# A change to a kernel

A Trainium2 kernel in raw Bass. Each change is traced through the code before it is run; then its result is given, and at the end why.

## The inputs

The reference program's inputs, by name, type and shape:

~~~text
x: float32 [8, 64, 512]
ctx_768: float32 [8, 1601, 384]
L0_xattn_Wq: float32 [512, 512]
L0_xattn_bq: float32 [512]
L0_xattn_Wk: float32 [384, 512]
L0_xattn_bk: float32 [512]
L0_xattn_Wv: float32 [384, 512]
L0_xattn_bv: float32 [512]
L0_xattn_Wo: float32 [512, 512]
L0_xattn_bo: float32 [512]
L0_attn_Wq: float32 [512, 512]
L0_attn_Wkv: float32 [512, 128]
L0_attn_Wk: float32 [128, 512]
L0_attn_Wv: float32 [128, 0]
L0_attn_Wo: float32 [512, 512]
L0_attn_q_g: float32 [32]
L0_attn_k_g: float32 [32]
L0_ffn_router_w: float32 [512, 8]
L0_ffn_router_b: float32 [8]
L0_ffn_w1: float32 [8, 512, 2048]
L0_ffn_b1: float32 [8, 2048]
L0_ffn_w2: float32 [8, 2048, 512]
L0_ffn_b2: float32 [8, 512]
~~~

## The kernel

This version passes the check below. Parts that the changes do not touch are left out, as marked.

~~~python
from contextlib import ExitStack
import concourse.bass as bass
from concourse import mybir
ALU = mybir.AluOpType
ACT = mybir.ActivationFunctionType
AX = mybir.AxisListType
F32 = mybir.dt.float32
F32R = mybir.dt.float32r
U32 = mybir.dt.uint32
I32 = mybir.dt.int32
P = 128
BANK = 512
LN_EPS = 1e-5
def kernel_body(nc, x, ctx_t, wq, bq_t, wk, bk_t, wv, bv_t, wo, bo, router_w, router_b,
                                w1, b1_t, w2, b2, out):
    B, NQ, D = x.shape
    DC, NK = ctx_t.shape[1:]
    T = B * NQ
    TT = T // P
    KD = D // P
    KC = DC // P
    HEADS, HD = 16, D // 16
    HPG = P // HD
    GROUPS = HEADS // HPG
    STEPS = HEADS // 2
    SCALE = float(HD) ** -0.5
    E, _, HID = w1.shape
    KT = (NK + P - 1) // P
    KLAST = NK - (KT - 1) * P
    CHUNK_TILES = [3, 3, 3, 4]
    CHUNKS = len(CHUNK_TILES)
    TILE0 = [sum(CHUNK_TILES[:c]) for c in range(CHUNKS)]
    KEY0 = [P * t for t in TILE0]
    KEYS = [min(NK, KEY0[c] + P * CHUNK_TILES[c]) - KEY0[c] for c in range(CHUNKS)]
    KEYS_EVEN = [n + n % 2 for n in KEYS]
    NKE = NK + NK % 2
    NK_PAD = -(-NK // 16) * 16
    KEYS_PAD = -(-max(KEYS_EVEN) // 16) * 16
    HALF = P // 2
    assert sum(CHUNK_TILES) == KT and max(KEYS_EVEN) <= BANK and T == BANK and D == BANK
    FULL = CHUNKS - 1
    assert len(set(KEYS[:FULL])) == 1
    UNITS = [2 + n for n in CHUNK_TILES]
    UNIT0 = [sum(UNITS[:c]) for c in range(CHUNKS)]
    HALF_UNITS = sum(UNITS)
    BATCH_UNITS = 2 * HALF_UNITS
    PROJ_BANKS = 3
    assert HALF_UNITS % PROJ_BANKS == 0
    HG = HID // (4 * P)
    HT = HID // P
    TOP_K = 2
    REST = P // 4
    BLOCK = P + REST
    ROWS = (P, REST)
    BT = len(ROWS)
    MOST = -(-T // BLOCK)
    assert TT == D // P
    MAX_BLOCKS = (TOP_K * T + (E - 1) * (BLOCK - 1)) // BLOCK + 1
    TABLE = MAX_BLOCKS + 1
    q_dram = nc.dram_tensor("q_scratch", (D, T), F32, kind="Internal").ap()
    xn_dram = nc.dram_tensor("xn_scratch", (T, D), F32, kind="Internal").ap()
# ... lines 62 to 65 left out
    with ExitStack() as stack:
        def sb(name, shape, dt, where=stack):
            return where.enter_context(nc.sbuf_tensor(name, shape, dt))
        def sem(name):
            return stack.enter_context(nc.semaphore(name))
        ps = stack.enter_context(nc.psum_tensor("ps", [P, 8, BANK], F32))
        SCORE_BANK, PROJ_BANK, PV_BANK = 0, 4, 7
# ... lines 73 to 99 left out
        LOW = 4 * (2 * KT * D + STEPS * NKE + 2 * KT * P + NK_PAD + 2 * STEPS * P + STEPS * NQ)
        used = [0]
        def place(name, shape, dt, where):
            n = 4
            for m in shape[1:]:
                n *= m
            used[0] += n
            return sb(name, shape, dt, where)
        def pad_to(n, name, where):
            assert used[0] <= n, (name, used[0], n)
            if used[0] < n:
                place(name, [P, (n - used[0]) // 4], F32, where)
        attn = ExitStack()
        v_mix = place("v_mix", [P, KT, STEPS, 2, HALF], F32R, attn)
        k_mix = place("k_mix", [P, STEPS, NKE], F32R, attn)
        pt_mix = place("pt_mix", [P, KT, 2, P], F32R, attn)
        probs = place("probs", [P, NK_PAD], F32, attn)
        qbd_hi = place("qbd_hi", [P, STEPS, P], F32R, attn)
        qbd_lo = place("qbd_lo", [P, STEPS, P], F32R, attn)
        q_both = place("q_both", [P, STEPS, NQ], F32, attn)
# ... lines 120 to 140 left out
        moe, used[0] = ExitStack(), 0
        w_raw = [None, place("w_raw1", [P, 2, 4, BANK], F32, moe)]
        w_hi = [place("w_hi0", [P, 2, 4, BANK], F32R, moe)]
        w_lo = [place("w_lo0", [P, 2, 4, BANK], F32R, moe)]
        h_part = place("h_part", [P, 2, BLOCK], F32, moe)
        h_sum = place("h_sum", [P, 4, BLOCK], F32, moe)
        h_mix = place("h_mix", [P, 4, 2, BLOCK], F32R, moe)
        stage2, at = ExitStack(), used[0]
        assert used[0] >= 4 * 2 * KT * D and used[0] + 4 * 2 * KD * T <= 4 * (2 * KT * D + STEPS // 2 * NKE)
        ot_hi = place("ot_hi", [P, KD, T], F32R, stage2)
        ot_lo = place("ot_lo", [P, KD, T], F32R, stage2)
        stage2.close()
        used[0] = at
        w_hi.append(place("w_hi1", [P, 2, 4, BANK], F32R, moe))
        w_lo.append(place("w_lo1", [P, 2, 4, BANK], F32R, moe))
        xn = place("xn", [P, TT, D], F32, moe)
        xt_hi = place("xt_hi", [P, KD, T], F32R, moe)
# ... lines 158 to 163 left out
        acc = place("acc", [P, TT, D], F32, moe)
        w_raw[0] = place("w_raw0", [P, 2, 4, BANK], F32, moe)
        bo_bc = place("bo_bc", [P, D], F32, moe)
        stage2, at = ExitStack(), used[0]
        wo_raw = place("wo_raw", [P, KD, D], F32, stage2)
        wo_hi = place("wo_hi", [P, KD, D], F32R, stage2)
        wo_lo = place("wo_lo", [P, KD, D], F32R, stage2)
        stage2.close()
# ... lines 172 to 181 left out
        before = place("before", [P, P], F32, moe)
# ... lines 183 to 215 left out
        PAD = E // 2
# ... lines 217 to 241 left out
        ctx_high, ctx_split = sem("ctx_high"), sem("ctx_split")
        proj_ready, proj_high, proj_split = sem("proj_ready"), sem("proj_high"), sem("proj_split")
        scores_ready, part_max, negmax_ready = sem("scores_ready"), sem("part_max"), sem("negmax_ready")
        exp_done, total_ready, rinv_ready, diag_ready = sem("exp_done"), sem("total_ready"), sem("rinv_ready"), sem("diag_ready")
# ... lines 246 to 268 left out
        def job_no(b, s):
            return CHUNKS + STEPS * b + s
        KEY_UNITS = [0, 1]
        def unit_no(b, s, k):
            return HALF_UNITS + BATCH_UNITS * b + HALF_UNITS * (s // CHUNKS) + UNIT0[s % CHUNKS] + k
        def key_units_done(b, g):
            return BATCH_UNITS * b + HALF_UNITS * (g // 2) + UNIT0[CHUNKS - 1] + KEY_UNITS[g % 2] + 1
        def frees(b, s):
            return 1 + (STEPS + 1) * b + s
        def value_units_done(b, s):
            return BATCH_UNITS * b + HALF_UNITS * (s // CHUNKS + 1)
        PIECES = 2
        PIECE = 4 // PIECES
        LAST_UNITS = BATCH_UNITS * B
        TILES_BEFORE = 3
        assert TILES_BEFORE * P <= (B - 1) * NQ and TT == TILES_BEFORE + 1
        EARLY = 3
        def units_of(s):
            half, c = (1 - s // CHUNKS) if s >= 0 else 0, s % CHUNKS
            units = [("values", TILE0[c] + i, half) for i in range(CHUNK_TILES[c])]
            for i in range(2):
                units.insert(KEY_UNITS[i], ("keys", 2 * half + i, c))
            return units
        def first_queries(quad, copy):
            to = (quad + 2 * copy) % HPG
            return (slice(HD * quad, HD * (quad + 1)), slice(HD * to, HD * (to + 1)), slice(quad // 2, STEPS, 2),
                    slice(NQ * (quad % 2), NQ * (quad % 2 + 1)))
        def x1_bank(t):
            return PROJ_BANK + t if t < TILES_BEFORE else t - TILES_BEFORE
        def hidden_bank(c):
            return 6 + c % 2
        HIDDEN_AHEAD = 2
        FOUND = slice(480, 480 + 4 * BT)
        def rows_of(t):
            return P if t < KT - 1 else KLAST
        def rows_moved_by(b):
            return 64 * b + 64
        def y_taken_by(b):
            return 1 + b
        def pieces_done(b, group, piece):
            return PIECES * (HG * b + group) + piece + 1
        def piece_of(piece):
            return slice(PIECE * piece, PIECE * (piece + 1))
        def three_pass(pe, acc_ap, a_hi, a_lo, b_hi, b_lo, start, stop):
            pe.matmul(acc_ap, a_hi, b_hi, start=start, stop=False)
            pe.matmul(acc_ap, a_hi, b_lo, start=False, stop=False)
            return pe.matmul(acc_ap, a_lo, b_hi, start=False, stop=stop)
        block = stack.enter_context(nc.Block())
        @block.sync
        def _(sp):
            def load_ctx(b, c, slot):
                n = KEYS[c]
                sp.dma_start(ctx_raw[slot][:, :, 0:n],
                             ctx_view[b, :, :, KEY0[c]:KEY0[c] + n] if isinstance(b, int) else
                             ctx_view[bass.ds(b, 1), :, :, KEY0[c]:KEY0[c] + n].rearrange("o p c n -> (o p) c n")
                             ).then_inc(ctx_loaded[slot], 16)
            def load_queries(b):
                for half in range(2):
                    sp.dma_start(q_both[half * HALF:(half + 1) * HALF],
                                 q_dram.rearrange("(s p) t -> p s t", p=HALF)[:, :, bass.ds(b * NQ, NQ)]
                                 ).then_inc(q_loaded, 16)
# ... lines 330 to 348 left out
            def batch(b, last):
                for s in range(STEPS):
                    if s == 0 and not last:
                        sp.wait_ge(qbd_ready, GROUPS * (b + 1))
                        load_queries(b + 1)
                    if not (last and s + 2 >= CHUNKS):
                        sp.wait_ge(ctx_split, job_no(b, s) + 1)
                        nb = b if s + 2 < CHUNKS or s + 2 >= STEPS else b + 1
                        if s + 2 >= STEPS:
                            nb = b + 1
                        load_ctx(nb, (s + 2) % CHUNKS, s % 2)
            with sp.Fori(0, B - 1) as b:
                batch(b, False)
            batch(B - 1, True)
            sp.wait_ge(proj_split, LAST_UNITS)
            sp.dma_start(wo_raw[:], wo.rearrange("(k p) n -> p k n", p=P)).then_inc(wo_loaded, 16)
            sp.dma_start(acc[:], x_rows).then_inc(x1_loaded, 16)
# ... lines 366 to 372 left out
            def load_w1(e, g, slot):
                cols = slice(g * BANK, (g + 1) * BANK)
                src = w1_view[e, :, :, cols] if isinstance(e, int) else \
                    w1_view[bass.ds(e, 1), :, :, cols].rearrange("o p k h -> (o p) k h")
                sp.dma_start(w_raw[slot][:, 0], src).then_inc(w1_loaded[slot], 16)
            def load_w2(e, g, slot):
                src = w2_view[e, g] if isinstance(e, int) else \
                    w2_view[bass.ds(e, 1), g].rearrange("o p j d -> (o p) j d")
                sp.dma_start(w_raw[slot][:, 1], src).then_inc(w2_loaded[slot], 16)
# ... lines 382 to 402 left out
        def _(pool):
            nc.gpsimd.memset(ident[:], 0.0).then_inc(zeroed, 1)
            nc.gpsimd.memset(qbd_hi[:].bitcast(F32), 0.0).then_inc(zeroed, 1)
            nc.gpsimd.memset(qbd_lo[:].bitcast(F32), 0.0).then_inc(zeroed, 1)
            nc.gpsimd.memset(no_query[:], 0.0).then_inc(zeroed, 1)
# ... lines 408 to 415 left out
            def make_norm_tables():
                for h in range(2):
                    nc.gpsimd.memset(head_of[h * HALF:(h + 1) * HALF, h:h + 1], 1.0).then_inc(tables_ready, 1)
                    pool.wait_ge(tables_ready, 2 * h + 1)
                    nc.gpsimd.affine_select(out=fold[:], in_=fold[:], compare_op=ALU.not_equal, fill=1.0, base=-h * NQ,
                                            pattern=[[-1, NQ]], channel_multiplier=1).then_inc(tables_ready, 1)
                    pool.wait_ge(tables_ready, 2 * h + 2)
                nc.gpsimd.affine_select(out=pick[:], in_=pick[:], compare_op=ALU.not_equal, fill=1.0, base=0,
                                        pattern=[[-2, GROUPS], [-1, 2], [-STEPS, 2], [0, HD]],
                                        channel_multiplier=1).then_inc(tables_ready, 1)
            def split_ctx(job_plus_1, c, loaded, free=None):
                slot, n = c % 2, KEYS_EVEN[c]
                pool.wait_ge(ctx_loaded[slot], loaded)
                if free is not None:
                    pool.wait_ge(proj_ready, free)
                nc.gpsimd.tensor_tensor(ctx_hi[slot][:, :, 0:n], ctx_raw[slot][:, :, 0:n],
                                        no_query[:].rearrange("p (o i) -> p o i", o=1).broadcast_to([P, KC, n]),
                                        ALU.add).then_inc(ctx_high, 1)
                pool.wait_ge(ctx_high, job_plus_1)
                nc.gpsimd.tensor_tensor(ctx_lo[slot][:, :, 0:n], ctx_raw[slot][:, :, 0:n],
                                        ctx_hi[slot][:, :, 0:n].bitcast(F32), ALU.subtract).then_inc(ctx_split, 1)
            def place_queries(b, g):
                for half in range(2):
                    for quad in range(HPG):
                        rows, cols = slice(HD * quad, HD * (quad + 1)), slice(NQ * (quad % 2), NQ * (quad % 2 + 1))
                        pairs = slice(2 * g, 2 * g + 2)
                        if half == 0:
                            last = nc.gpsimd.tensor_tensor(qbd_hi[rows, pairs, cols], q_both[rows, pairs, :],
                                                           no_query[rows, :].rearrange("p (o i) -> p o i", o=1
                                                                                       ).broadcast_to([HD, 2, NQ]),
                                                           ALU.add)
                        else:
                            last = nc.gpsimd.tensor_tensor(qbd_lo[rows, pairs, cols], q_both[rows, pairs, :],
                                                           qbd_hi[rows, pairs, cols].bitcast(F32), ALU.subtract)
                    if half == 0:
                        last.then_inc(qbd_high, 1)
# ... lines 452 to 459 left out
            def batch(b, last):
                for s in range(STEPS):
                    if not (last and s + 1 >= CHUNKS):
                        split_ctx(job_no(b, s + 1) + 1, (s + 1) % CHUNKS,
                                  16 * (CHUNKS // 2 + 1 + (STEPS // 2) * b + (s + 1) // 2), unit_no(b, s, 0))
                    if s % 2 == 1 and not last:
                        pool.wait_ge(scores_ready, CHUNKS * (STEPS * b + s + 1))
                        pool.wait_ge(ctx_split, job_no(b, s + 1) + 1)
                        if s == 1:
                            pool.wait_ge(q_loaded, 32 * (b + 1))
                        place_queries(b + 1, s // 2)
            with pool.Fori(0, B - 1) as b:
                batch(b, False)
            batch(B - 1, True)
            early = slice(0, TILES_BEFORE * P)
            pool.wait_ge(ot_high, GROUPS)
# ... lines 476 to 481 left out
            pool.wait_ge(wo_high, 1)
            nc.gpsimd.tensor_tensor(wo_lo[:], wo_raw[:], wo_hi[:].bitcast(F32), ALU.subtract).then_inc(wo_split, 1)
            pool.wait_ge(x1_loaded, 16)
            pool.wait_ge(bo_loaded, 16)
# ... lines 486 to 489 left out
            nc.gpsimd.iota(expert_no[:], pattern=[[1, E]], base=0, channel_multiplier=0,
                           allow_small_or_imprecise_dtypes=True).then_inc(numbers_ready, 1)
            nc.gpsimd.tensor_copy(rw_hi[:], rw_raw[:]).then_inc(rw_high, 1)
            pool.wait_ge(rw_high, 1)
            nc.gpsimd.tensor_tensor(rw_lo[:], rw_raw[:], rw_hi[:].bitcast(F32), ALU.subtract).then_inc(rw_split, 1)
            nc.gpsimd.iota(slot_no[:], pattern=[[1, BLOCK]], base=0, channel_multiplier=0,
                           allow_small_or_imprecise_dtypes=True).then_inc(numbers_ready, 1)
            nc.gpsimd.iota(block_no[:], pattern=[[1, TABLE]], base=0, channel_multiplier=0,
                           allow_small_or_imprecise_dtypes=True).then_inc(numbers_ready, 1)
            nc.gpsimd.affine_select(out=before[:], in_=ones[:], compare_op=ALU.is_gt, fill=0.0, base=0,
                                    pattern=[[1, P]], channel_multiplier=-1).then_inc(numbers_ready, 1)
            nc.gpsimd.iota(token_no[:], pattern=[[P, TT]], base=0, channel_multiplier=1,
                           allow_small_or_imprecise_dtypes=True).then_inc(numbers_ready, 1)
            nc.gpsimd.iota(from_end[:], pattern=[[P, TT]], base=1 - T, channel_multiplier=1,
                           allow_small_or_imprecise_dtypes=True).then_inc(numbers_ready, 1)
            nc.gpsimd.memset(gate_next[:], 0.0).then_inc(rows_cleared, 1)
            nc.gpsimd.memset(idx_next[:].bitcast(F32), 0.0).then_inc(rows_cleared, 1)
# ... lines 507 to 510 left out
            def gather_rows(b, moved=None):
                pool.wait_ge(xn_stored, 16)
                pool.wait_ge(idx_ready, b + 1)
                if moved is not None:
                    pool.reg_add(moved, moved, 32)
                for u in range(BT):
                    nc.gpsimd.indirect_dma_start(xg_raw[0:ROWS[u], u, :], None, xn_dram,
                                                 bass.IndirectOffsetOnAxis(idx_next[0:ROWS[u], u:u + 1], 0),
                                                 bounds_check=T - 1).then_inc(rows_moved, 16)
            def add_rows(b, moved, all_moved):
                pool.wait_ge(sums_stored, 16)
                pool.wait_ge(gate_set, b + 1)
                pool.wait_ge(rows_moved, moved)
                for u in range(BT):
                    pool.wait_ge(y_taken[u], y_taken_by(b + 1))
                    if u == 0:
                        pool.reg_add(all_moved, all_moved, 64)
                    else:
                        pool.reg_add(moved, moved, 32)
                    nc.gpsimd.indirect_dma_start(out_flat, bass.IndirectOffsetOnAxis(idx_cur[0:ROWS[u], u:u + 1], 0),
                                                 y_gated[0:ROWS[u], u, :], None, bounds_check=T - 1, compute_op=ALU.add).then_inc(rows_moved, 16)
# ... lines 532 to 548 left out
        def _(act):
            def warm(fn, i):
                nc.scalar.activation(warmed[:, i:i + 1], ones[:, 0:1], fn)
# ... lines 552 to 558 left out
            for k in range(KD):
                act.wait_ge(xt_ready, k + 1)
                nc.scalar.copy(xt0_hi[:, k, :], ps[:, k, :]).then_inc(xt_high, 1)
            def proj_high_part(unit, n, bank):
                kind, a, c = unit
                act.wait_ge(proj_ready, n + 1)
                if kind == "keys":
                    m = KEYS_EVEN[c]
                    for i in range(2):
                        rows = slice(i * HALF, (i + 1) * HALF)
                        last = nc.scalar.activation(k_mix[rows, 2 * a + i, KEY0[c]:KEY0[c] + m], ps[rows, bank, 0:m],
                                                    ACT.Identity, bias=bk_sb[rows, a:a + 1])
                    last.then_inc(proj_high, 1)
                else:
                    r, w, pairs = rows_of(a), D // 2, slice(c * STEPS // 2, (c + 1) * STEPS // 2)
                    nc.scalar.copy(v_mix[0:r, a, pairs, 0, :], ps[0:r, bank, 0:w].rearrange("p (s c) -> p s c", c=HALF)
                                   ).then_inc(proj_high, 1)
            def job_high(b, s, ks):
                for k in ks:
                    n = UNIT0[s % CHUNKS] + k
                    bank = PROJ_BANK + (n % PROJ_BANKS)
                    proj_high_part(units_of(s if b is not None else CHUNKS + s)[k],
                                   unit_no(b, s, k) if b is not None else n, bank)
            act.wait_ge(wkv_loaded, 32)
            nc.scalar.copy(wk_hi[:], wkv_raw[:, 0]).then_inc(wkv_high, 1)
            nc.scalar.copy(wv_hi[:], wkv_raw[:, 1]).then_inc(wkv_high, 1)
            act.wait_ge(bias_loaded, 48)
            for c in range(CHUNKS):
                job_high(None, c, range(UNITS[c]))
                if c == 0:
# ... lines 589 to 591 left out
                    for copy in range(2):
                        for quad in range(HPG):
                            src, to, pairs, cols = first_queries(quad, copy)
                            last = nc.scalar.copy(qbd_hi[to, pairs, cols], q_out[src, :, 0:NQ])
                    last.then_inc(qbd_high, GROUPS)
            def context_high(cols):
                for g in range(GROUPS):
                    nc.scalar.activation(ot_hi[:, g, cols], ot_raw[:, g, cols], ACT.Identity,
                                         bias=bv_sb[:, g:g + 1]).then_inc(ot_high, 1)
            def step(b, s, before, last=False):
                act.wait_ge(negmax_ready, STEPS * b + s + 1)
                w = KEY0[FULL]
                nc.scalar.activation(probs[:, 0:w].rearrange("p (c k) -> p c k", c=FULL),
                                     ps[:, SCORE_BANK:SCORE_BANK + FULL, 0:KEYS[0]], ACT.Exp,
                                     bias=negmax[:, 0:1], accum_out=rowsum[:, 0:1]).then_inc(exp_done, 1)
                nc.scalar.activation(probs[:, w:NK], ps[:, SCORE_BANK + FULL, 0:KEYS[FULL]], ACT.Exp,
                                     bias=negmax[:, 0:1], accum_out=rowsum[:, 1:2]).then_inc(exp_done, 1)
                has_job = not (last and s >= CHUNKS)
                if has_job:
                    job_high(b, s, range(EARLY))
                for c in range(CHUNKS):
                    act.wait_ge(pt_ready, CHUNKS * (STEPS * b + s) + c + 1)
                    n = CHUNK_TILES[c]
                    nc.scalar.copy(pt_mix[:, TILE0[c]:TILE0[c] + n, 0, :],
                                   ps[:, SCORE_BANK + c, 0:n * P].rearrange("p (t r) -> p t r", t=n)
                                   ).then_inc(pt_high, 1)
                if last and s == CHUNKS - 1:
                    act.wait_ge(pv_free, frees(B - 1, 0))
                    context_high(slice(0, TILES_BEFORE * P))
                if has_job:
                    job_high(b, s, range(EARLY, UNITS[s % CHUNKS]))
                if last and s == CHUNKS:
                    act.wait_ge(wo_loaded, 16)
                    nc.scalar.copy(wo_hi[:], wo_raw[:]).then_inc(wo_high, 1)
            act.wait_ge(q_stored, 16)
            step(0, 0, None)
# ... lines 628 to 631 left out
            for s in range(1, STEPS):
                step(B - 1, s, (B - 1, s - 1), last=True)
            warm(ACT.Sqrt, 2)
            act.wait_ge(pv_free, frees(B, 0))
            context_high(slice(TILES_BEFORE * P, T))
            def w1_high_piece(group, piece, b=0):
                slot = group % 2
                if piece == 0:
                    act.wait_ge(w1_loaded[slot], 16 * (HG // 2 * b + group // 2 + 1))
                nc.scalar.copy(w_hi[slot][:, 0, piece_of(piece), :], w_raw[slot][:, 0, piece_of(piece), :]
                               ).then_inc(w1_high, 1)
            def w2_high_piece(group, piece, b=0):
                slot = group % 2
                if piece == 0:
                    act.wait_ge(w2_loaded[slot], 16 * (HG // 2 * b + group // 2 + 1))
                nc.scalar.copy(w_hi[slot][:, 1, piece_of(piece), :], w_raw[slot][:, 1, piece_of(piece), :]
                               ).then_inc(w2_high, 1)
            def deviations(half):
                w = slice(half * TT // 2, (half + 1) * TT // 2)
                act.wait_ge(var_ready, 2 + half)
                nc.scalar.activation(sd[:, w], ve[:, w], ACT.Sqrt).then_inc(sd_ready, 1)
            def turned_high(half):
                cols = slice(half * T // 2, (half + 1) * T // 2)
                for i in range(2):
                    act.wait_ge(xt_ready, KD + 2 * half + i + 1)
                    nc.scalar.copy(xt_hi[:, 2 * i:2 * i + 2, cols],
                                   ps[:, 4 + 2 * half + i, :].rearrange("p (k t) -> p k t", k=2)).then_inc(xt_high, 1)
# ... lines 659 to 675 left out
            def gathered_high(b):
                for half in range(2):
                    act.wait_ge(xg_turned, 2 * b + half + 1)
                    nc.scalar.copy(xg_mix[:, 2 * half:2 * half + 2, 0, :],
                                   ps[:, 4 + half, 0:2 * BLOCK].rearrange("p (k s) -> p k s", k=2)).then_inc(xg_high, 1)
            def low_term(b, c):
                act.wait_ge(h_ready, HT * b + c + 1)
                nc.scalar.activation(h_part[:, c % 2, :], ps[:, hidden_bank(c), BLOCK:2 * BLOCK], ACT.Identity,
                                     bias=b1_cur[:, 0, c:c + 1]).then_inc(h_parted, 1)
            def relu_high(b, c):
                act.wait_ge(h_summed, HIDDEN_AHEAD + HT * b + c + 1)
                nc.scalar.activation(h_mix[:, c % 4, 0, :], h_sum[:, c % 4, :], ACT.Relu).then_inc(h_high, 1)
            def weight_high(b, c):
                g, i = c // 4, c % 4
                if i < 2:
                    w1_high_piece(g + 1, i, b)
                else:
                    w2_high_piece(g + 1, i - 2, b)
            def gate_rows(b):
                act.wait_ge(gate_set, b + 1)
                act.wait_ge(rows_moved, rows_moved_by(b))
                for u in range(BT):
                    act.wait_ge(y_turned, BT * b + u + 1)
                    nc.scalar.activation(y_gated[0:ROWS[u], u, :], ps[0:ROWS[u], 4 + u, :], ACT.Identity,
                                         scale=gate_cur[0:ROWS[u], u:u + 1]).then_inc(y_taken[u], 1)
# ... lines 701 to 723 left out
        def _(dve):
            steps = [0]
            def step(ins):
                steps[0] += 1
                ins.then_inc(vector_step, 1)
                dve.wait_ge(vector_step, steps[0])
# ... lines 730 to 768 left out
            dve.wait_ge(tables_ready, 5)
            def proj_low_part(unit, n, bank):
                kind, a, c = unit
                dve.wait_ge(proj_high, n + 1)
                if kind == "keys":
                    m = KEYS_EVEN[c]
                    cols = slice(KEY0[c], KEY0[c] + m)
                    for i in range(2):
                        rows, other = slice(i * HALF, (i + 1) * HALF), slice((1 - i) * HALF, (2 - i) * HALF)
                        last = nc.vector.scalar_tensor_tensor(out=k_mix[other, 2 * a + i, cols], in0=ps[rows, bank, 0:m],
                                                              scalar=bk_sb[rows, a:a + 1],
                                                              in1=k_mix[rows, 2 * a + i, cols].bitcast(F32),
                                                              op0=ALU.add, op1=ALU.subtract)
                    last.then_inc(proj_split, 1)
                else:
                    r, w, pairs = rows_of(a), D // 2, slice(c * STEPS // 2, (c + 1) * STEPS // 2)
                    nc.vector.tensor_tensor(v_mix[0:r, a, pairs, 1, :],
                                            ps[0:r, bank, 0:w].rearrange("p (s c) -> p s c", c=HALF),
                                            v_mix[0:r, a, pairs, 0, :].bitcast(F32), ALU.subtract).then_inc(proj_split, 1)
            def job_low(b, s, ks):
                for k in ks:
                    n = UNIT0[s % CHUNKS] + k
                    bank = PROJ_BANK + (n % PROJ_BANKS)
                    proj_low_part(units_of(s if b is not None else CHUNKS + s)[k],
                                  unit_no(b, s, k) if b is not None else n, bank)
            def take_context(b, s):
                n = STEPS * b + s
# ... lines 796 to 810 left out
            def tokens_of(b):
                return slice(b * NQ, (b + 1) * NQ) if isinstance(b, int) else bass.ds(b * NQ, NQ)
            def normalise(b):
                dve.wait_ge(pv_taken, STEPS * (b + 1) + 1)
                dve.wait_ge(spread_ready, b + 1)
                nc.vector.tensor_tensor(ot_raw[:, :, tokens_of(b)], ot_raw[:, :, tokens_of(b)],
                                        ps[:, PV_BANK, 2 * P:4 * P].rearrange("p (g q) -> p g q", g=GROUPS),
                                        ALU.mult).then_inc(pv_free, 1)
            for c in range(CHUNKS):
                job_low(None, c, range(UNITS[c]))
                if c == 0:
                    dve.wait_ge(qbd_high, GROUPS)
                    for copy in range(2):
                        for quad in range(HPG):
                            src, to, pairs, cols = first_queries(quad, copy)
                            last = nc.vector.tensor_tensor(qbd_lo[to, pairs, cols], q_out[src, :, 0:NQ],
                                                           qbd_hi[src, pairs, cols].bitcast(F32), ALU.subtract)
                    last.then_inc(qbd_ready, GROUPS)
            def context_low(cols):
                for g in range(GROUPS):
                    dve.wait_ge(ot_high, GROUPS + g + 1)
                    nc.vector.scalar_tensor_tensor(out=ot_lo[:, g, cols], in0=ot_raw[:, g, cols], scalar=bv_sb[:, g:g + 1],
                                                   in1=ot_hi[:, g, cols].bitcast(F32), op0=ALU.add,
                                                   op1=ALU.subtract).then_inc(ot_split, 1)
            def add_product(t):
                bank = x1_bank(t)
                dve.wait_ge(x1_product, t + 1)
                dve.wait_ge(bo_added, t + 1)
                step(nc.vector.tensor_tensor(acc[:, t, :], ps[:, bank, :], acc[:, t, :], ALU.add))
                step(nc.vector.bn_stats(stat[:, t, :], acc[:, t, :]))
            def softmax(b, s, before, last=False):
# ... lines 842 to 846 left out
                dve.wait_ge(part_max, n + 1)
                nc.vector.tensor_reduce(negmax[:], mx[:], AX.X, ALU.max, negate=True).then_inc(negmax_ready, 1)
                if before is not None:
                    take_context(*before)
                has_job = not (last and s >= CHUNKS)
                if has_job:
                    job_low(b, s, range(EARLY))
                if last and s == STEPS - 1:
                    add_product(0)
                dve.wait_ge(exp_done, 2 * n + 2)
                nc.vector.tensor_reduce(total[:], rowsum[:], AX.X, ALU.add).then_inc(total_ready, 1)
                for c in range(CHUNKS):
# ... lines 859 to 867 left out
                    if c == 1:
                        dve.wait_ge(rinv_ready, n + 1)
                        nc.vector.tensor_scalar(rinv_all[:, :, s], head_of[:], rinv[:, 0:1], None,
                                                ALU.mult).then_inc(diag_ready, 1)
                if s == 0 and before is not None:
                    normalise(before[0])
                if has_job:
# ... lines 875 to 880 left out
            for s in range(1, STEPS):
                softmax(B - 1, s, (B - 1, s - 1), last=True)
            take_context(B - 1, STEPS - 1)
            add_product(1)
            normalise(B - 1)
            context_low(slice(TILES_BEFORE * P, T))
            def turned_low(half):
                cols = slice(half * T // 2, (half + 1) * T // 2)
                for i in range(2):
                    dve.wait_ge(xt_high, KD + 2 * half + i + 1)
                    nc.vector.tensor_tensor(xt_lo[:, 2 * i:2 * i + 2, cols],
                                            ps[:, 4 + 2 * half + i, :].rearrange("p (k t) -> p k t", k=2),
                                            xt_hi[:, 2 * i:2 * i + 2, cols].bitcast(F32), ALU.subtract).then_inc(xt_split, 1)
# ... lines 894 to 897 left out
            def w1_low_piece(group, piece, b=0):
                slot = group % 2
                dve.wait_ge(w1_high, pieces_done(b, group, piece))
                nc.vector.tensor_tensor(w_lo[slot][:, 0, piece_of(piece), :], w_raw[slot][:, 0, piece_of(piece), :],
                                        w_hi[slot][:, 0, piece_of(piece), :].bitcast(F32),
                                        ALU.subtract).then_inc(w1_split, 1)
            def w2_low_piece(group, piece, b=0):
                slot = group % 2
                dve.wait_ge(w2_high, pieces_done(b, group, piece))
                nc.vector.tensor_tensor(w_lo[slot][:, 1, piece_of(piece), :], w_raw[slot][:, 1, piece_of(piece), :],
                                        w_hi[slot][:, 1, piece_of(piece), :].bitcast(F32),
                                        ALU.subtract).then_inc(w2_split, 1)
# ... lines 910 to 972 left out
            def take_rows(b):
                dve.wait_ge(idx_product, b + 1)
                for u in range(BT):
                    n = ROWS[u]
                    found = ps[0:n, 5, FOUND].rearrange("p (u i) -> p u i", i=4)[:, u:u + 1, :]
                    nc.vector.tensor_copy(idx_next[0:n, u:u + 1], found[:, :, 0])
                    last = nc.vector.tensor_reduce(gate_next[0:n, u:u + 1], found[:, :, 1:3], AX.X, ALU.add)
                last.then_inc(idx_ready, 1)
            def rows_in_use(b):
                dve.wait_ge(idx_ready, b + 1)
                for u in range(BT):
                    dve.wait_ge(y_taken[u], y_taken_by(b))
                dve.wait_ge(rows_moved, 64 * b + 32)
                nc.vector.tensor_copy(idx_cur[:], idx_next[:])
                nc.vector.tensor_copy(gate_cur[:], gate_next[:]).then_inc(gate_set, 1)
            def gathered_low(b):
                for half in range(2):
                    dve.wait_ge(xg_high, 2 * b + half + 1)
                    nc.vector.tensor_tensor(xg_mix[:, 2 * half:2 * half + 2, 1, :],
                                            ps[:, 4 + half, 0:2 * BLOCK].rearrange("p (k s) -> p k s", k=2),
                                            xg_mix[:, 2 * half:2 * half + 2, 0, :].bitcast(F32), ALU.subtract
                                            ).then_inc(xg_low, 1)
            def take_bias(expert):
                nc.vector.tensor_copy(b1_cur[:], b1_sb[:, expert, :]).then_inc(b1_set, 1)
            def sum_hidden(b, c):
                dve.wait_ge(h_parted, HT * b + c + 1)
                nc.vector.tensor_tensor(h_sum[:, c % 4, :], ps[:, hidden_bank(c), 0:BLOCK], h_part[:, c % 2, :],
                                        ALU.add).then_inc(h_summed, 1)
            def relu_low(b, c):
                dve.wait_ge(h_high, HT * b + c + 1)
                nc.vector.scalar_tensor_tensor(out=h_mix[:, c % 4, 1, :], in0=h_sum[:, c % 4, :], scalar=0.0,
                                               in1=h_mix[:, c % 4, 0, :].bitcast(F32), op0=ALU.max,
                                               op1=ALU.subtract).then_inc(h_split, 1)
            def weight_low(b, c):
                g, i = c // 4, c % 4
                if i < 2:
                    w1_low_piece(g + 1, i, b)
                else:
                    w2_low_piece(g + 1, i - 2, b)
            def sum_outputs(b):
                for m in range(KD):
                    dve.wait_ge(y_product, KD * b + m + 1)
                    nc.vector.tensor_reduce(yt[:, m, :], ps[:, m, 0:2 * BLOCK].rearrange("p (i s) -> p s i", i=2),
                                            AX.X, ALU.add).then_inc(y_summed, 1)
# ... lines 1017 to 1088 left out
        def _(pe):
            def turn(src, bank0, n):
                pe.wait_ge(xn_ready, n)
                for k in range(KD):
                    for t in range(TT):
                        last = pe.transpose(ps[:, bank0 + k, t * P:(t + 1) * P], src[:, t, k * P:(k + 1) * P], ident[:])
                    last.then_inc(xt_ready, 1)
            pe.wait_ge(ident_ready, 1)
            pe.wait_ge(psum_zeroed, 1)
            turn(xn0, 0, TT)
            pe.wait_ge(wq_split, 1)
            pe.wait_ge(xt_split, KD)
            for m in range(KD):
                for k in range(KD):
                    last = three_pass(pe, ps[:, 4 + m, :], wq_hi[:, k, m * P:(m + 1) * P], wq_lo[:, k, m * P:(m + 1) * P],
                                      xt0_hi[:, k, :], xt0_lo[:, k, :], k == 0, k == KD - 1)
                last.then_inc(q_ready, 1)
            def project(unit, n, bank):
                kind, a, c = unit
                for k in range(KC):
                    if kind == "keys":
                        slot, m, cols = c % 2, KEYS_EVEN[c], slice(a * P, (a + 1) * P)
                        last = three_pass(pe, ps[:, bank, 0:m], wk_hi[:, k, cols], wk_lo[:, k, cols],
                                          ctx_hi[slot][:, k, 0:m], ctx_lo[slot][:, k, 0:m], k == 0, k == KC - 1)
                    else:
                        chunk = max(i for i in range(CHUNKS) if TILE0[i] <= a)
                        slot, r, w = chunk % 2, rows_of(a), D // 2
                        keys = slice((a - TILE0[chunk]) * P, (a - TILE0[chunk]) * P + r)
                        cols = slice(c * w, (c + 1) * w)
                        last = three_pass(pe, ps[0:r, bank, 0:w], ctx_hi[slot][:, k, keys], ctx_lo[slot][:, k, keys],
                                          wv_hi[:, k, cols], wv_lo[:, k, cols], k == 0, k == KC - 1)
                last.then_inc(proj_ready, 1)
            def run_job(b, s, ks):
                for k in ks:
                    local = UNIT0[s % CHUNKS] + k
                    n = unit_no(b, s, k) if b is not None else local
                    if k == 0:
                        pe.wait_ge(ctx_split, job_no(b, s) + 1 if b is not None else s + 1)
                    if b is not None or local >= PROJ_BANKS:
                        pe.wait_ge(proj_split, n - PROJ_BANKS + 1)
                    project(units_of(s if b is not None else CHUNKS + s)[k], n, PROJ_BANK + local % PROJ_BANKS)
            pe.wait_ge(wkv_split, 2)
            pe.wait_ge(q_done, KD - 1)
            for c in range(CHUNKS):
                run_job(None, c, range(UNITS[c]))
            def context(b, s):
                n = STEPS * b + s
                pe.wait_ge(proj_split, value_units_done(b, s))
                pe.wait_ge(pt_split, CHUNKS * (n + 1))
                pe.wait_ge(pv_free, frees(b, s))
                for t in range(KT):
                    r = rows_of(t)
                    last = pe.matmul(ps[:, PV_BANK, 0:2 * P], v_mix[0:r, t, s, :, :], pt_mix[0:r, t, :, :],
                                     start=(t == 0), stop=(t == KT - 1))
                if s == STEPS - 1:
                    pe.wait_ge(diag_ready, n + 1)
                    last = pe.matmul(ps[0:2 * STEPS, PV_BANK, 2 * P:2 * P + NQ], rinv_all[:].rearrange("p h s -> p (h s)"),
                                     fold[:], start=True, stop=True)
                last.then_inc(pv_ready, 1)
            def spread(b):
                pe.wait_ge(pv_free, frees(b, STEPS))
                for g in range(GROUPS):
                    last = pe.matmul(ps[:, PV_BANK, 2 * P + g * NQ:2 * P + (g + 1) * NQ], pick[:, g, :], rinv_t[:],
                                     start=True, stop=True)
                last.then_inc(spread_ready, 1)
            def output_projection(t):
                pe.wait_ge(wo_split, 1)
                pe.wait_ge(ot_early, 1)
                for k in range(KD):
                    if t >= TILES_BEFORE:
                        pe.wait_ge(ot_split, k + 1)
                    rows = slice(t * P, (t + 1) * P)
                    last = three_pass(pe, ps[:, x1_bank(t), :], ot_hi[:, k, rows], ot_lo[:, k, rows], wo_hi[:, k, :],
                                      wo_lo[:, k, :], k == 0, k == KD - 1)
                last.then_inc(x1_product, 1)
            def step(b, s, before, last_batch=False):
                g, n = s // 2, STEPS * b + s
                if s % 2 == 0:
                    pe.wait_ge(qbd_ready, GROUPS * b + g + 1)
                    pe.wait_ge(proj_split, key_units_done(b, g))
                for c in range(CHUNKS):
                    if before is not None:
                        pe.wait_ge(pt_split, CHUNKS * (n - 1) + c + 1)
                    m = KEYS_EVEN[c]
                    cols = slice(KEY0[c], KEY0[c] + m)
                    pe.matmul(ps[:, SCORE_BANK + c, 0:m], qbd_hi[:, s, :], k_mix[:, s, cols], start=True, stop=False)
                    pe.matmul(ps[:, SCORE_BANK + c, 0:m], qbd_lo[:, s, :], k_mix[:, s, cols], start=False,
                              stop=True).then_inc(scores_ready, 1)
                if before is not None:
                    context(*before)
                has_job = not (last_batch and s >= CHUNKS)
                if has_job:
                    run_job(b, s, range(EARLY))
                if last_batch and s >= STEPS - 2:
                    output_projection(s - (STEPS - 2))
                for c in range(CHUNKS):
                    if c == 0 or c == FULL:
                        pe.wait_ge(exp_done, 2 * n + (1 if c == 0 else 2))
                    for i in range(CHUNK_TILES[c]):
                        r = rows_of(TILE0[c] + i)
                        key = KEY0[c] + i * P
                        last = pe.transpose(ps[0:r, SCORE_BANK + c, i * P:(i + 1) * P], probs[:, key:key + r], ident[:])
                    last.then_inc(pt_ready, 1)
                if s == 0 and before is not None:
                    spread(before[0])
                if has_job:
                    run_job(b, s, range(EARLY, UNITS[s % CHUNKS]))
            step(0, 0, None)
            with pe.Fori(0, B - 1) as b:
                for s in range(1, STEPS):
                    step(b, s, (b, s - 1))
                step(b + 1, 0, (b, STEPS - 1))
            for s in range(1, STEPS):
                step(B - 1, s, (B - 1, s - 1), last_batch=True)
            context(B - 1, STEPS - 1)
            spread(B - 1)
            for t in range(TILES_BEFORE - 1, TT):
                output_projection(t)
            def turn_half(half):
                pe.wait_ge(xn_ready, TT + (half + 1) * TT // 2)
                for k in range(KD):
                    for i in range(TT // 2):
                        col = (k % 2 * TT // 2 + i) * P
                        last = pe.transpose(ps[:, 4 + 2 * half + k // 2, col:col + P],
                                            xn[:, half * TT // 2 + i, k * P:(k + 1) * P], ident[:])
                    if k % 2 == 1:
                        last.then_inc(xt_ready, 1)
            def logits_half(half):
                cols = slice(half * T // 2, (half + 1) * T // 2)
                pe.wait_ge(rw_split, 1)
                for k in range(KD):
                    if k % 2 == 0:
                        pe.wait_ge(xt_split, KD + 2 * half + k // 2 + 1)
                    last = three_pass(pe, ps[0:E, 1 + half, 0:T // 2], rw_hi[:, k, :], rw_lo[:, k, :], xt_hi[:, k, cols],
                                      xt_lo[:, k, cols], k == 0, k == KD - 1)
                last.then_inc(logits_product, 1)
            for half in range(2):
                turn_half(half)
                logits_half(half)
            pe.wait_ge(logits_t_ready, 2)
            for t in range(TT):
                last = pe.transpose(ps[:, 0, t * E:(t + 1) * E], logits_t[:, t * P:(t + 1) * P], ident[0:E, 0:E])
            last.then_inc(logits_turned, 1)
            pe.wait_ge(numbers_ready, 6)
            pe.wait_ge(keep_ready, 1)
            pe.matmul(ps[:, 4, 0:TT * E], before[:], keep[:].rearrange("p t e -> p (t e)"), start=True, stop=False)
            for t in range(1, TT):
                last = pe.matmul(ps[:, 4, t * E:TT * E], ones[:], keep[:, 0:TT - t, :].rearrange("p t e -> p (t e)"),
                                 start=False, stop=(t == TT - 1))
            last.then_inc(ranks_product, 1)
            for t in range(TT):
                last = pe.matmul(ps[:, 6, 0:E], ones[:], keep[:, t, :], start=(t == 0), stop=(t == TT - 1))
            last.then_inc(counts_product, 1)
            pe.wait_ge(gates_ready, 1)
            for t in range(TT):
                last = pe.transpose(ps[0:E, 3, t * P:(t + 1) * P], gates[:, t, :], ident[:])
            last.then_inc(gates_turned, 1)
            def find_rows(b):
                pe.wait_ge(sel_ready, b + 1)
                for u in range(BT):
                    for t in range(TT):
                        last = pe.matmul(ps[0:ROWS[u], 5, FOUND.start + 4 * u:FOUND.start + 4 * u + 4],
                                         sel[:, t, u * P:u * P + ROWS[u]], who[:, 0, t, :], start=(t == 0), stop=(t == TT - 1))
                last.then_inc(idx_product, 1)
            def turn_rows(b, moved):
                pe.wait_ge(rows_moved, moved)
                for half in range(2):
                    for k in range(2):
                        for u in range(BT):
                            n, d = ROWS[u], slice((2 * half + k) * P, (2 * half + k + 1) * P)
                            last = pe.transpose(ps[:, 4 + half, k * BLOCK + u * P:k * BLOCK + u * P + n],
                                                xg_raw[0:n, u, d], ident[0:n, 0:n])
                    last.then_inc(xg_turned, 1)
            def doubled(bank, hi, lo, mix, first, end):
                both, high = ps[:, bank, 0:2 * BLOCK], ps[:, bank, 0:BLOCK]
                pe.matmul(both.rearrange("p (i s) -> p i s", i=2), hi, mix, start=first, stop=False)
                return pe.matmul(high, lo, mix[:, 0, :], start=False, stop=end)
            def hidden(b, c):
                g, i = c // 4, c % 4
                pe.wait_ge(h_summed, HT * b + c + 1)
                cols = slice(i * P, (i + 1) * P)
                for k in range(KD):
                    if i == 0:
                        pe.wait_ge(w1_split, pieces_done(b, g, k // PIECE))
                    if c == 0:
                        pe.wait_ge(xg_low, 2 * b + k // 2 + 1)
                    last = doubled(hidden_bank(c), w_hi[g % 2][:, 0, k, cols], w_lo[g % 2][:, 0, k, cols], xg_mix[:, k, :, :],
                                   k == 0, k == KD - 1)
                last.then_inc(h_ready, 1)
            def outputs(b, c):
                g, i = c // 4, c % 4
                pe.wait_ge(w2_split, pieces_done(b, g, i // PIECE))
                pe.wait_ge(h_split, HT * b + c + 1)
                for m in range(KD):
                    if c == 0:
                        pe.wait_ge(y_summed, KD * b + m + 1)
                    cols = slice(m * P, (m + 1) * P)
                    last = doubled(m, w_hi[g % 2][:, 1, i, cols], w_lo[g % 2][:, 1, i, cols], h_mix[:, c % 4, :, :],
                                   c == 0, c == HT - 1)
                    if c == HT - 1:
                        last.then_inc(y_product, 1)
            def turn_outputs(b):
                for u in range(BT):
                    for m in range(KD):
                        if u == 0:
                            pe.wait_ge(y_summed, KD * (b + 1) + m + 1)
                        last = pe.transpose(ps[0:ROWS[u], 4 + u, m * P:(m + 1) * P], yt[:, m, u * P:u * P + ROWS[u]], ident[:])
                    last.then_inc(y_turned, 1)
            find_rows(0)
            pe.wait_ge(gates_t_ready, 1)
            for t in range(TT):
                pe.matmul(ps[:, t, :], gates_t[:, t * P:(t + 1) * P], b2_sb[:], start=True,
                          stop=True).then_inc(b2_product, 1)
            turn_rows(0, 32)
            for c in range(HIDDEN_AHEAD):
# ... lines 1304 to 1320 left out
_INS = ["x", "ctx_t", "wq", "bq_t", "wk", "bk_t", "wv", "bv_t", "wo", "bo", "router_w", "router_b",
        "w1", "b1_t", "w2", "b2"]
def kernel(**inputs):
# ... lines 1324 to 1328 left out
    def columns(v):
        return v.reshape(-1, 128).T
# ... lines 1331 to 1344 left out
    for name in _INS:
        v = _np.ascontiguousarray(laid[name])
        arrays[f"in_{name}_dram"] = v
        args.append(nc.dram_tensor(f"in_{name}_dram", v.shape, _mybir.dt.from_np(v.dtype), kind="ExternalInput").ap())
    args.append(nc.dram_tensor("out_0_dram", a["x"].shape, _mybir.dt.float32, kind="ExternalOutput").ap())
# ... lines 1350 to 1353 left out
~~~

## The check

Each version is built for the chip and then run in the instruction-level simulator with its race detector on. The run must end, and the outputs must be finite and agree with the reference within bounds. A version can fail by a data race, a semaphore race, a deadlock, NaN or inf, wrong values, a read of memory that it has not written, or a refusal by the build. The simulator fills memory that was never written with NaN and refuses most reads of bytes that still belong to an earlier tile. The race detector takes semaphore waits and drains, with what follows from them, as order. Queue order serves between TensorE's matmuls and transposes, except in the row-tile case below; on another engine it does not order a compute instruction's write after an earlier compute instruction's read, whatever the distance. It also counts as data races, when nothing orders them, two engines on one PSUM bank and 32-partition quadrant, reads included; two matmuls from different row tiles of one tiling mode into one bank and quadrant; and two Pool instructions in which different Q7 cores both read or both write the same 16 partitions, the cores being counted from each operand's start partition. A wait on an engine's compute instruction covers its earlier compute instructions. Most reads of SBUF or PSUM bytes last written under another tensor's name are refused, padding included.

## Change 1, to the kernel above

~~~diff
--- before.py
+++ after.py
@@ -1131,6 +1131,9 @@
             pe.wait_ge(q_done, KD - 1)
             for c in range(CHUNKS):
                 run_job(None, c, range(UNITS[c]))
+            def unread(n, bank, a, b):
+                for _ in range(n):
+                    pe.matmul(ps[:, bank, :], a, b, start=True, stop=True)
             def context(b, s):
                 n = STEPS * b + s
                 pe.wait_ge(proj_split, value_units_done(b, s))
@@ -1181,6 +1184,9 @@
                     run_job(b, s, range(EARLY))
                 if last_batch and s >= STEPS - 2:
                     output_projection(s - (STEPS - 2))
+                elif last_batch and s >= CHUNKS:
+                    pe.wait_ge(proj_split, LAST_UNITS)
+                    unread(12, 6, qbd_hi[:, s, :], k_mix[:, s, 0:BANK])
                 for c in range(CHUNKS):
                     if c == 0 or c == FULL:
                         pe.wait_ge(exp_done, 2 * n + (1 if c == 0 else 2))
@@ -1189,6 +1195,8 @@
                         key = KEY0[c] + i * P
                         last = pe.transpose(ps[0:r, SCORE_BANK + c, i * P:(i + 1) * P], probs[:, key:key + r], ident[:])
                     last.then_inc(pt_ready, 1)
+                if last_batch and s >= CHUNKS:
+                    unread(5, 6, qbd_hi[:, s, :], k_mix[:, s, 0:BANK])
                 if s == 0 and before is not None:
                     spread(before[0])
                 if has_job:
@@ -1201,6 +1209,7 @@
             for s in range(1, STEPS):
                 step(B - 1, s, (B - 1, s - 1), last_batch=True)
             context(B - 1, STEPS - 1)
+            unread(4, 6, wo_hi[:, 0, 0:P], wo_hi[:, 0, :])
             spread(B - 1)
             for t in range(TILES_BEFORE - 1, TT):
                 output_projection(t)
@@ -1224,11 +1233,14 @@
                 last.then_inc(logits_product, 1)
             for half in range(2):
                 turn_half(half)
+                unread(5, 3, wo_hi[:, 0, 0:P], wo_hi[:, 0, :])
                 logits_half(half)
+                unread(3 - half, 3, wo_hi[:, 0, 0:P], wo_hi[:, 0, :])
             pe.wait_ge(logits_t_ready, 2)
             for t in range(TT):
                 last = pe.transpose(ps[:, 0, t * E:(t + 1) * E], logits_t[:, t * P:(t + 1) * P], ident[0:E, 0:E])
             last.then_inc(logits_turned, 1)
+            unread(11, 3, wo_hi[:, 0, 0:P], wo_hi[:, 0, :])
             pe.wait_ge(numbers_ready, 6)
             pe.wait_ge(keep_ready, 1)
             pe.matmul(ps[:, 4, 0:TT * E], before[:], keep[:].rearrange("p t e -> p (t e)"), start=True, stop=False)
~~~

### Trace

1. Hunks in order.
 - `unread(n, bank, a, b)` issues n matmuls into `ps[:, bank, :]`, each start and stop, with no increment.
 - Last batch, s = 4 and 5: `wait_ge(proj_split, LAST_UNITS)`, then 12 into bank 6 from `qbd_hi[:, s, :]` and `k_mix[:, s, 0:BANK]`.
 - Last batch, s = 4..7: 5 more into bank 6 after the probability transposes.
 - After `context(B - 1, STEPS - 1)`: 4 into bank 6 from `wo_hi`.
 - Around `logits_half`: 5 into bank 3, then 3 or 2.
 - After `logits_turned`: 11 into bank 3.

2. Operands. `qbd_hi[:, s, :]` is [128,128] and `k_mix[:, s, 0:512]` is [128,512], both F32R. `wo_hi[:, 0, 0:P]` and `wo_hi[:, 0, :]` have the same shapes and dtype. The output is 512 fp32, one bank. All use 128 rows, so no second row tile appears. Legal.

3. Can the new wait stall? Units number HALF_UNITS before the loop, BATCH_UNITS*(B-1) in it, and HALF_UNITS in steps 0..3 of the last batch: BATCH_UNITS*B in total, which is LAST_UNITS. PE issues the last at s = 3. ScalarE copies and VectorE splits them in step 3, using transposes of step 3 already issued. Nothing there needs step 4's transposes. The wait is met.

4. Does bank 6 still have readers at s = 4? Projection banks are 4 + n % 3, so bank 6 is one. `proj_low_part` waits `proj_high` before its own read and then raises `proj_split`, so LAST_UNITS covers both ScalarE's and VectorE's reads. The s = 6 and s = 7 fillers have no wait of their own but follow the s = 4 wait on PE. No later user of bank 6 comes before `output_projection(2)`; products 0 and 1 use banks 4 and 5.

5. Does a filler damage product 2? `x1_bank(2)` is 6. The last filler there precedes `spread(B - 1)` on PE, and the product opens with `k == 0` as start, clearing the bits and overwriting. The Trainium skill's PSUM page says matmuls land in issue order. `add_product(2)` has its `x1_product` gate. Closed.

6. Are `k_mix` columns 0:512 written for s = 4..7? KEY0 is 0, 384, 768, 1152; chunks 0 and 1 cover 0..767. Keys units with a = 2, 3 write s = 4..7, and the `proj_split` waits order them. `place_queries` is skipped in the last batch, so `qbd_hi` is not rewritten through it.

7. Does a later tensor land on those bytes first? With KT = 13 and NKE about 1602, v_mix ends at 53248 and k_mix's s = 4 slice starts near 78880. `ot_hi` starts at 58112 and `ot_lo` ends at 74496, and the assertion bounds it below s = 4. `w_lo1` reaches 90880 and `xn` 99072, so they do overlap slices 4..7. VectorE's `normalise(B - 1)` waits `spread_ready`, which follows all k_mix fillers on PE. The remaining loads and tensors over `qbd_hi` are in left-out lines.

8. `wo_hi` first read: ScalarE writes it in step 4; `output_projection(0)` at s = 6 waits `wo_split`, and Pool's wo_lo instruction waited `wo_high`. The four fillers after the context are covered.

9. Bank 3. It last held scores and transposed probabilities. `context(B - 1, 7)` waits `pt_split` to CHUNKS*STEPS*B, closing ScalarE's and VectorE's chunk work. Then `x1_bank(3)` is 0, turned halves use 4..7, logits 1 and 2, logit transposes 0. The next use is the gate transpose into bank 3, full rows, later on PE; its consumer waits `gates_turned`. No printed collision.

10. Do late fillers read `wo_hi` after its bytes change owner? `stage2.close()` frees it, and other tensors are placed from the same start. `wo_raw` takes the first 8192 bytes, so slice k = 0 of `wo_hi` is bytes 8192..10239. Before this change its last reader was `output_projection(3)`; now it is read past both logits halves. What lies at 8192..10239 is in the left-out allocations. The printed lines neither show an overlap written that early nor exclude one.

11. Increments: each `last.then_inc` sits before its filler, and `unread` does not rebind `last`. Counts are unchanged.

12. The riskiest access is the late `wo_hi` read of step 10, which would be a refused stale read or a race; no printed writer meets it. Bank 6 is closed by the LAST_UNITS wait and bank 3 by `pt_split`. A pass is forecast, with the unseen overlay as the remaining doubt.

Verdict before the run: it passes the check (chance of passing: 66 in 100).

### Result

The version passed the check. It also gave the right result on a Trainium2 chip.

## Why change 1 passed

A near version failed with a data race:

~~~text
PsumBankConflict: PSUM bank conflict (core 0): PE WRITE(ps) and the earlier Activation READ(ps) both use PSUM bank 6, partitions 0-31, and nothing orders them: the earlier instruction is Activation instruction #846 and engine PE is only synchronized with Activation instructions through #839.
Prior Instruction I-1200 : ACT TensorCopy wait:S[proj_ready]>=336 out=[dt.float32r@v_mix_set+12800:[[13312, 65], [128, 4], [1, 64]]] in=[dt.float32@ps_set+3072:[[4096, 65], [1, 256]]]  update:S[proj_high]++1
[cut]
~~~

From that version to this one:

~~~diff
--- before.py
+++ after.py
@@ -1186,4 +1186,5 @@
                     output_projection(s - (STEPS - 2))
                 elif last_batch and s >= CHUNKS:
+                    pe.wait_ge(proj_split, LAST_UNITS)
                     unread(12, 6, qbd_hi[:, s, :], k_mix[:, s, 0:BANK])
                 for c in range(CHUNKS):
~~~

The fragile place is the first filler of the last batch at s = 4, which writes PSUM bank 6. The message's `proj_ready` 336 equals LAST_UNITS with B = 8, from UNITS 5, 5, 5, 6. Unit 335 is the last, local number 20, so it sits in bank 4 + 20 % 3 = 6. ScalarE reads it in `proj_high_part`, and VectorE reads it again in `proj_low_part`.

Without the added line, PE's strongest `proj_split` wait by then was 333, from `pe.wait_ge(proj_split, n - PROJ_BANKS + 1)` at n = 335. `context(B - 1, 3)` asks only 315, and the key wait at s = 4 only 331. The `pt_split` waits cover ScalarE up to its probability copies, but the late units come after those copies. That fits the message: PE was synchronized through #839, while the read of bank 6 was #846, a 65-partition value tile.

`pe.wait_ge(proj_split, LAST_UNITS)` closes it. VectorE raises that count to 336 only after waiting `proj_high` and finishing its own read, so both readers are done. The later bank 6 fillers stand behind the same wait on PE. The rule, two engines on one bank and quadrant with nothing ordering them, is in the message and on the Trainium skill's PSUM page.

The trace in hindsight. Step 4 decided it: LAST_UNITS covers both readers of bank 6. It did not compute the 333 that PE would otherwise have had.

Step 3's "HALF_UNITS before the loop" is false for PE's printed loop: `step(0, 0, None)` is peeled, so 21 + 5 = 26 units precede it, 294 run in it and 16 follow. The total of 336 stands.

Step 9's "full rows" is false: the gate transpose writes `ps[0:E, 3, ...]`, E rows.

Steps 7 and 10 rested partly on left-out lines, for the bytes over `qbd_hi` and `wo_hi`. The simulator pass settles that the checker met no race or refused read there; the chip result was also right.

To carry over. When filler matmuls write a bank that a rotating projection used, compare the last unit in that bank with the largest count the tensor engine has already waited for. A wait tied to slot reuse leaves the final units uncovered.
